# A change to a kernel

A Trainium2 kernel in raw Bass. Each change is traced through the code before it is run; then its result is given, and at the end why.

## The inputs

From the reference program:

~~~python
kernel_name = 'mk_decoder_postln_d1_seqx_r4_7f9eba'
~~~

The reference program's inputs, by name, type and shape:

~~~text
x: float32 [32, 112, 256]
ctx_1024: float32 [32, 375, 256]
mask_BxSxS2_ff0: float32 [32, 112, 375]
L0_attn_norm1_w: float32 [256]
L0_attn_in_proj_w: float32 [1064, 256]
L0_attn_conv_w: float32 [544, 1, 4]
L0_attn_conv_b: float32 [544]
L0_attn_A_param: float32 [8, 16]
L0_attn_dt_bias: float32 [8]
L0_attn_D_skip: float32 [8]
L0_attn_out_proj_w: float32 [256, 512]
L0_attn_out_proj_b: float32 [256]
L0_attn_norm2_w: float32 [256]
L0_attn_fc1_w: float32 [1024, 256]
L0_attn_fc1_b: float32 [1024]
L0_attn_fc2_w: float32 [256, 1024]
L0_attn_fc2_b: float32 [256]
L0_xattn_ln_g: float32 [256]
L0_xattn_ln_b: float32 [256]
L0_xattn_cln_g: float32 [256]
L0_xattn_cln_b: float32 [256]
L0_xattn_Wq: float32 [256, 1024]
L0_xattn_Wkv: float32 [256, 128]
L0_xattn_Wout: float32 [1024, 256]
L0_xattn_W1: float32 [256, 2048]
L0_xattn_W2: float32 [1024, 256]
L0_ffn_w1: float32 [1024, 256]
L0_ffn_b1: float32 [1024]
L0_ffn_w2: float32 [256, 1024]
L0_ffn_b2: float32 [256]
~~~

## The kernel

This version passes the check below. Parts that the changes do not touch are left out, as marked.

~~~python
from contextlib import ExitStack
import numpy as np
import concourse.bass as bass
from concourse import mybir
FP32 = mybir.dt.float32
INT32 = mybir.dt.int32
FP16 = mybir.dt.float16
FP8 = mybir.dt.float8e4
ALU = mybir.AluOpType
ACT = mybir.ActivationFunctionType
B, S, D = 32, 112, 256
J = 375
GB = 4
NG = B // GB
T = GB * S
KD = D // 128
# ... lines 17 to 20 left out
Q = 16
NQ = S // Q
HALF = Q // 2
HG = HM // 2
HID = 4 * D
KH = HID // 128
HA, DH = 16, 64
KA = HA * DH // 128
# ... lines 29 to 31 left out
XR = 3
# ... lines 33 to 35 left out
    def __init__(self, sem, per, first=0, apart=None):
        self.sem, self.per, self.first, self.apart = sem, per, first, apart
    def value(self, i, k):
        return i * self.per + (k + self.first)
def hold(eng, count, i, k=0, apart=None):
    v = count.value(i, k)
    if isinstance(v, int) and v <= 0:
        return
    eng.wait_ge(count.sem, v)
    if apart is not None:
        eng.sem_inc(apart, 1)
# ... lines 47 to 65 left out
        self.nc, self.at = nc, at
# ... lines 67 to 71 left out
def mixer(nc, ctx0, PS, ident, i_in, x_dram, xm_dram, bc_roots, w):
    sb = Arena(nc, SCAN_AT)
# ... lines 74 to 103 left out
    sb = Arena(nc, MIXED_AT)
    w_out = sb("w_out", [128, KI, D])
    ua = sb("m_u", [128, KI, T])
    X = sb("m_X", [S, XR, GB, D])
# ... lines 108 to 122 left out
    def count(name, per):
        return Count(ctx0.enter_context(nc.semaphore(name)), per)
    conv_b, n1w, n2w, fb1 = cols[:, 0:6], cols[:, 6:8], cols[:, 8:10], cols[:, 10:18]
# ... lines 126 to 185 left out
    def bank(n):
        return PS[:, n, :]
# ... lines 188 to 193 left out
    def token(i, b):
# ... lines 195 to 235 left out
    def tensor(pe, column_means):
# ... lines 237 to 288 left out
        def scan(i):
# ... lines 290 to 302 left out
            for b in range(GB):
# ... lines 304 to 307 left out
                for j in range(NQ):
                    rows, at = (j + 1) * Q, slice(j * HG * Q, (j + 1) * HG * Q)
                    for c in range(2):
                        for g in range(2):
                            part = slice(64 * g, 64 * g + 64)
# ... lines 313 to 351 left out
        def down(i, b0=0, b1=GB):
# ... lines 353 to 565 left out
    def vector(dve, mean_weights, centred):
# ... lines 567 to 609 left out
        def silu(i, m, src, dst):
            dve.wait_ge(a_th.sem, a_th.value(i, m + 1))
            dve.scalar_tensor_tensor(out=dst, in0=th[:, m % 2, :], scalar=1.0, in1=src, op0=ALU.add, op1=ALU.mult).then_inc(a_si.sem, 1)
# ... lines 613 to 625 left out
        def softplus(i):
# ... lines 627 to 630 left out
            for c in range(9, -1, -1):
                dve.wait_ge(a_dt.sem, a_dt.value(i, n))
                dve.scalar_tensor_tensor(out=Rs[:, :], in0=Rs[:, :], scalar=LOG1P[c], in1=ew, op0=ALU.add, op1=ALU.mult).then_inc(a_dt.sem, 1)
# ... lines 634 to 636 left out
            dve.tensor_tensor(D2[:, 1, :], Rs[:, :], relu, ALU.add).then_inc(a_dt.sem, 1)
        def factors(i, between=None):
# ... lines 639 to 644 left out
            dve.tensor_scalar(Rs[:, :], Rs[:, :], -1.0, 1.0, ALU.mult, ALU.add).then_inc(a_dt.sem, 1)
# ... lines 646 to 679 left out
        def scan(i):
            def gate(b):
                dve.wait_ge(b_y.sem, b_y.value(i, b + 1))
                dst = ua[:, :, b * S:(b + 1) * S]
                for k in range(KI):
                    dve.scalar_tensor_tensor(out=dst[:, k], in0=ua[:, k, b * S:(b + 1) * S], scalar=dskip[:, k:k + 1],
                                             in1=bank(4 + b % 2)[:, k * S:(k + 1) * S], op0=ALU.mult, op1=ALU.add).then_inc(b_yt.sem, 1)
# ... lines 687 to 694 left out
        def mixed_b(i):
            hold(dve, x_out[i % XR], i // XR)
            for c in range(2):
                dve.wait_ge(b_op.sem, b_op.value(i, 2 * c + 2))
                dst = x1[:, i % XR, 2 * c:2 * c + 2, :]
                dve.tensor_tensor(dst, bank(6 + c)[0:S, :].rearrange("p (b d) -> p b d", d=D), X[:, i % XR, 2 * c:2 * c + 2, :], ALU.add).then_inc(b_x1.sem, 1)
                dve.wait_ge(b_x1.sem, b_x1.value(i, 2 * c + 1))
                dve.tensor_tensor(dst, dst, bo[:, :].unsqueeze(1).to_broadcast([S, 2, D]), ALU.add).then_inc(b_x1.sem, 1)
        def result_b(i):
            def ready(b):
                if b % 2 == 0:
# ... lines 706 to 709 left out
                    dve.tensor_tensor(dst, bank(4 + c)[0:S, :].rearrange("p (b d) -> p b d", d=D), dst, ALU.add).then_inc(b_s.sem, 1)
# ... lines 711 to 774 left out
        def result_half(c):
# ... lines 776 to 778 left out
            dve.tensor_tensor(dst, bank(4 + c)[0:S, :].rearrange("p (b d) -> p b d", d=D), dst, ALU.add).then_inc(b_s.sem, 1)
# ... lines 780 to 787 left out
    def gpsimd(pool):
# ... lines 789 to 816 left out
        def right(i):
# ... lines 818 to 825 left out
            pool.tensor_tensor(Ej[:, :, :, :], f_lo, f_hi[:, 0:1].to_broadcast([128, 2, GB, NQ - 1]), ALU.mult).then_inc(a_R.sem, 1)
# ... lines 827 to 829 left out
            pool.tensor_tensor(Ej[:, :, :, :], Ej[:, :, :, :], Xj[:, :, :, :], ALU.add).then_inc(a_R.sem, 1)
# ... lines 831 to 842 left out
            for j in range(1, NQ):
# ... lines 844 to 851 left out
                pool.tensor_tensor(Rb[:, :, :, j * S:j * S + m], r1[:, :, :, 0:m], r2[:, :, :, 0:m], ALU.add).then_inc(a_R.sem, 1)
                n += 1
                pool.wait_ge(a_R.sem, a_R.value(i, n))
        def residuals_b(i):
            pool.wait_ge(b_nv.sem, b_nv.value(i, b_nv.per))
            for c in range(2):
                dst = x1[:, i % XR, 2 * c:2 * c + 2, :]
                pool.tensor_tensor(dst, dst, X[:, i % XR, 2 * c:2 * c + 2, :], ALU.add).then_inc(b_r.sem, 1)
                pool.wait_ge(b_r.sem, b_r.value(i, 2 * c + 1))
                pool.tensor_tensor(dst, dst, bf2[:, :].unsqueeze(1).to_broadcast([S, 2, D]), ALU.add).then_inc(b_r.sem, 1)
# ... lines 862 to 878 left out
ROWS = 128
# ... lines 880 to 900 stand in the diff
TH = GH * S
# ... lines 902 to 914 stand in the diff
    for n in range(KH):
# ... lines 916 to 924 stand in the diff
    tiles = [(kind, f) for f in range(KH) for kind in ("gate", "value")]
# ... lines 926 to 934 stand in the diff
AT_FIRST = schedule_first(AT)
START = [("token", 0), ("token", 1), ("mlp", 0), ("mlp", 1), ("query", 0), ("mlp", 2), ("query", 1), ("mlp", 3), ("query", 2),
         ("mlp", 4), ("query", 3), ("mlp", 5), ("query", 4), ("mlp", 6), ("kv", 0), ("query", 5), ("mlp", 7), ("query", 6), ("query", 7)]
# ... lines 938 to 956 stand in the diff
        self.last, _ = self.places([x for x in body if x not in AHEAD])
        self.base = [n0[k] - self.per[k] for k in range(SEATS)]
    def places(self, order):
        n, at = [0] * SEATS, {}
# ... lines 961 to 974 left out
def norm_stats(dve, i, src, bn, mv, done, width, k0=0, ready=lambda b: None):
# ... lines 976 to 978 left out
    for b in range(width):
        dve.wait_ge(done.sem, done.value(i, k0 + b + 1))
        dve.bn_aggr(mv[:, b, :], bn[:, b, :]).then_inc(done.sem, 1)
def norm_root(dve, i, mv, st, done, width, k0=0):
    v, y, t = st[:, 0:width], st[:, width:2 * width], st[:, 2 * width:3 * width]
    dve.wait_ge(done.sem, done.value(i, k0 + 2 * width))
    dve.tensor_scalar(v, mv[:, 0:width, 1], LN_EPS, None, ALU.add).then_inc(done.sem, 1)
    dve.wait_ge(done.sem, done.value(i, k0 + 2 * width + 1))
# ... lines 987 to 991 left out
def attention(nc, ctx0, PS, apart, ident, xm_dram, ctx_dram, ctx_turned, roots_dram, mask_dram, out_dram, w):
    sb = Arena(nc, ARENA_AT)
    cx = sb("x_cx", [JP, JT, D])
    cols = sb("x_cols", [128, 8])
    fb1 = sb("f_b1", [128, KH])
# ... lines 997 to 1002 left out
    X = sb("X", [S, XB, GB, D])
    wq = sb("x_wq", [128, KD, HA * DH])
    fb2 = sb("f_b2", [S, D])
    fw2q = sb("f_w2q", [128, KH, D], FP8)
    fb2q = sb("f_b2q", [S, D], FP16)
    xs = sb("x_xs", [S, GB, D])
    xn = sb("x_xn", [128, KD, T])
    qT = sb("x_qT", [128, GB, KA * S])
# ... lines 1011 to 1013 left out
    kT = sb("x_kT", [128, 2, J])
    vT = sb("x_vT", [128, JW])
    va = sb("x_va", [128, 2, JC, DH])
    mk = sb("x_mk", [ROWS, SLOT, J])
    pr = sb("x_pr", [ROWS, 2 * SLOT, JW])
# ... lines 1019 to 1026 stand in the diff
    hq = sb("f_hq", [128, KH, T], FP8)
    oT = sb("x_oT", [128, KD, T])
    fxn = sb("f_xn", [128, KD, T])
# ... lines 1030 to 1033 left out
    fw1 = sb("f_w1", [128, KD, HID])
    assert sb.at <= ARENA_END
    def count(name, per, first=0):
        return Count(ctx0.enter_context(nc.semaphore(name)), per, first, apart)
# ... lines 1038 to 1048 left out
    s_q = count("f_q", 0)
    l_cx = count("x_lcx", 16 * GB)
# ... lines 1051 to 1057 stand in the diff
    w_mean = count("w_mean", 0)
    w_done = count("w_done", 0)
    l_mk = [count(f"x_lmk{n}", 16 * STEPS // SLOT) for n in range(SLOT)]
    full = [count(f"x_full{n}", 0) for n in range(SEATS)]
# ... lines 1062 to 1067 left out
    h_s = count("h_s", U)
    h_m = count("h_m", U)
    h_e = count("h_e", U)
# ... lines 1071 to 1078 stand in the diff
    f_s = count("f_s", 2, 1)
    f_ln = count("f_ln", LN)
    f_out = count("f_out", 16, 1)
    t_o = count("t_o", KD)
    t_oT = count("t_oT", KD)
# ... lines 1084 to 1087 left out
    t_fx = count("t_fx", 1)
    t_up = count("t_up", KH)
    t_hq = count("t_hq", KH)
    t_dn = count("t_dn", 1)
    t_s = count("t_s", 1)
    t_fl = count("t_fl", HLN)
    t_out = count("t_out", 16)
    def bank(n):
        return PS[:, n, :]
    def token(ap, i, b):
        return ap[:, i % XB, b, :]
    def vacant(eng, it, piece):
        k, n = seats.before(it, piece)
        if n > 0:
            eng.wait_ge(free[k].sem, n)
        return bank(MISC[k]), full[k].sem
    def filled(eng, it, piece):
        k, n = seats.before(it, piece)
        eng.wait_ge(full[k].sem, n + 1)
        return bank(MISC[k]), free[k].sem
    def emptied(eng, it, piece):
        k, n = seats.before(it, piece)
# ... lines 1110 to 1127 stand in the diff
        return i - 1 if b == 0 else i
    def early_loads(sp):
# ... lines 1130 to 1141 left out
    def centred(dve):
        dve.wait_ge(w_mean.sem, 1)
        for k in range(KD):
            dve.scalar_tensor_tensor(out=wkv[:, k, :], in0=wkv[:, k, :], scalar=cg[:, k:k + 1], in1=bank(4)[:, 0:2 * DH],
                                     op0=ALU.mult, op1=ALU.subtract).then_inc(w_done.sem, 1)
# ... lines 1147 to 1153 stand in the diff
        def contexts(i, b):
# ... lines 1155 to 1178 stand in the diff
        def roots_in(i, b):
            sp.wait_ge(l_rs.sem, l_rs.value(i, 16 * (b + 1)))
            sp.dma_start(rb[:, :], roots_dram[:, :].rearrange("p t -> (p t)").unsqueeze(0).to_broadcast([128, J])).then_inc(l_rb.sem, 16)
        def tokens_in(i):
            sp.dma_start(X[:, i % XB, :, :], xm_dram[i * GB:(i + 1) * GB, :, :].rearrange("b s d -> s b d")).then_inc(l_x[i % XB].sem, 16)
        def group(it, first=False, last=False):
            for p in range(STEPS):
                if p == 13 and not first and not last:
                    sp.wait_ge(o_s.sem, o_s.value(it, 0))
                    tokens_in(it + 1)
                if p + 3 < STEPS:
# ... lines 1190 to 1197 stand in the diff
                    tokens_out(LAST)
                if first and p == MLP_NORM + 4:
# ... lines 1200 to 1214 left out
                    if g + (n + 1) // GB < NG:
                        contexts(g + (n + 1) // GB, (n + 1) % GB)
# ... lines 1217 to 1223 stand in the diff
            sp.wait_ge(f_ln.sem, f_ln.value(i, LN))
            sp.dma_start(out_dram[i * GB:(i + 1) * GB, :, :].rearrange("b s d -> s b d"), so[:, :, :]).then_inc(f_out.sem, 16)
# ... lines 1226 to 1239 left out
        sp.dma_start(w1[:, :, :], w["x_w1"]).then_inc(l_w1.sem, 16)
        roots_out(0, 0)
# ... lines 1242 to 1253 stand in the diff
            sp.dma_start(out_dram[b0:b0 + GH, :, :].rearrange("b s d -> s b d"), xs[:, pair_of(h), :]).then_inc(t_out.sem, 16)
        sp.wait_ge(f_out.sem, f_out.value(NG - 1, 0))
        sp.wait_ge(t_out.sem, t_out.value(2, 0))
    def gpsimd(pool):
        pool.wait_ge(l_w2.sem, 2 * 16)
# ... lines 1259 to 1306 stand in the diff
                last = pe.matmul(to[:, 0:T], weights[:, k, at:at + 128], moving[:, k, :], start=(k == 0), stop=(k == KD - 1))
            last.then_inc(done, 1)
        def tokens(it, piece, src):
            to, done = vacant(pe, it, piece)
# ... lines 1311 to 1314 left out
        def part(it, piece):
            kind, n = piece[0], piece[-1]
            if kind == "out":
                out_part(it, piece[1], n)
# ... lines 1319 to 1325 stand in the diff
                        at = (b % 2) * D + c * 128
                        last = pe.transpose(to[0:S, at:at + 128], oT[:, c, b * S:(b + 1) * S], ident[:, :])
# ... lines 1328 to 1350 left out
            elif kind == "down":
# ... lines 1352 to 1354 left out
                to, done = vacant(pe, it, piece)
# ... lines 1356 to 1360 left out
            elif kind == "kv":
                pe.wait_ge(c_ln.sem, c_ln.value(held_by(it, n), CLN * (n + 1)))
                to, done = vacant(pe, it, piece)
# ... lines 1364 to 1366 left out
        def group(it, first=False, last=False):
            for p in range(STEPS):
# ... lines 1369 to 1395 stand in the diff
                last = pe.matmul(end_bank(h, c), lhs, rhs, start=(m == 0), stop=(m == KA + KH - 1))
            if k1 == KA + KH:
                last.then_inc(t_o.sem, 1)
        def end_back(h):
            pe.wait_ge(t_oT.sem, t_oT.value(h, KD))
# ... lines 1401 to 1414 stand in the diff
                    at = k * TH + b * S
                    last = pe.transpose(to[:, at:at + S], xs[:, GH * h + b, k * 128:(k + 1) * 128], ident[0:S, 0:S])
            last.then_inc(t_ft.sem, 1)
        def end_up(h, n0, n1):
            if n0 == 0:
                pe.wait_ge(t_fx.sem, t_fx.value(h, 1))
# ... lines 1421 to 1447 stand in the diff
            if first and p == W1_AT and slot == "X":
# ... lines 1449 to 1454 left out
        for piece in START:
# ... lines 1456 to 1462 left out
        group(0, first=True)
# ... lines 1464 to 1467 left out
        for it in range(1, NG - 1):
# ... lines 1469 to 1482 stand in the diff
    def scalar(act, mlp):
        def exps(i, p):
            for e in range(2):
                k = 2 * (p % SLOT) + e
                act.wait_ge(h_m.sem, h_m.value(i, 2 * p + e + 1))
                act.activation(pr[:, k, 0:J], pr[:, k, 0:J], ACT.Exp, scale=-1.0, bias=mx[:, k:k + 1], accum_out=sums[:, k:k + 1]).then_inc(h_e.sem, 1)
        def scaled(i, p):
            k = 2 * (p % SLOT)
# ... lines 1491 to 1504 stand in the diff
                src, done = filled(act, it, piece)
                if it >= 0:
                    emptied(act, it, ("value", KH - 1))
                act.activation(xn[:, n, :], src[:, 0:T], ACT.Identity, scale=ln_g[:, n:n + 1], bias=ln_b[:, n:n + 1]).then_inc(done, 1)
            elif kind == "query":
# ... lines 1510 to 1512 left out
                act.activation(qT[:, :, n * S:(n + 1) * S], src[:, 0:T].rearrange("p (b s) -> p b s", s=S), ACT.Copy,
                               scale=float(DH) ** -0.5).then_inc(done, 1)
            elif kind == "gate":
                src, _ = filled(act, it, piece)
# ... lines 1517 to 1521 left out
            elif kind == "ftoken":
                src, done = filled(act, it, piece)
                act.activation(fxn[:, n, :], src[:, 0:T], ACT.Copy).then_inc(done, 1)
            elif kind == "up":
# ... lines 1526 to 1528 left out
                act.activation(hq[:, n, :], src[:, 0:T], ACT.Relu, bias=fb1[:, n:n + 1], saturate=False).then_inc(done, 1)
            elif kind == "kv":
                src, done = filled(act, it, piece)
                hold(act, h_s, held_by(it, n), 2 * NP * (n - 1))
# ... lines 1533 to 1539 stand in the diff
                act.activation(oT[:, piece[1], :], src[:, 0:T], ACT.Copy).then_inc(done, 1)
        def parts(it, p, slot, first, last):
            for piece in (AT_FIRST if first else AT)[p, slot]:
                if not (first and piece in BEHIND) and not (last and piece in AHEAD):
# ... lines 1544 to 1554 stand in the diff
                    end_out(0, p - (STEPS - 2))
        def end_out(h, c):
            if h == 0 and c == 0:
                filled(act, NG - 1, ("back", 1))
            act.wait_ge(t_o.sem, t_o.value(h, c + 1))
# ... lines 1560 to 1572 stand in the diff
            if piece[0] == "mlp":
# ... lines 1574 to 1576 left out
        group(0, first=True)
        act.wait_ge(l_up.sem, 2 * 16)
        for it in range(1, NG - 1):
# ... lines 1580 to 1591 stand in the diff
        x_bn, c_bn, o_bn, f_bn = (bn[:, GB * n:GB * n + GB, :] for n in range(4))
        x_mv, c_mv, o_mv, f_mv = (mv[:, GB * n:GB * n + GB, :] for n in range(4))
        x_st, c_st, o_st, f_st = (st[:, 16 * n:16 * n + 12] for n in range(4))
        def highest(i, p):
            k = 2 * (p % SLOT)
            dve.wait_ge(l_mk[p % SLOT].sem, l_mk[p % SLOT].value(i, 16 * (p // SLOT + 1)))
            for e in range(2):
# ... lines 1599 to 1619 stand in the diff
                dve.wait_ge(l_cx.sem, l_cx.value(i, 16 * (b + 1)))
# ... lines 1621 to 1654 left out
        def part(it, piece):
            kind, n = piece[0], piece[-1]
            if kind == "gate":
# ... lines 1658 to 1661 left out
                dve.scalar_tensor_tensor(out=ff[:, n, :], in0=th[:, n % 2, :], scalar=1.0, in1=src[:, 0:T], op0=ALU.add, op1=ALU.mult).then_inc(done, 1)
# ... lines 1663 to 1666 left out
            elif kind == "kv":
                src, _ = filled(dve, it, piece)
                dve.tensor_scalar(vT[DH:2 * DH, 0:J], src[DH:2 * DH, 0:J], kvb[DH:2 * DH, :], None, ALU.add).then_inc(c_v.sem, 1)
                dve.wait_ge(c_v.sem, c_v.value(held_by(it, n), n + 1))
                last = n - 1 if n > 0 else GB - 1
                if held_by(it, n) > 0 or n > 0:
                    at = held_by(it, n) if n > 0 else held_by(it, n) - 1
                    dve.wait_ge(l_va[last % 2].sem, l_va[last % 2].value(at, VPARTS * 16 * (last // 2 + 1)))
                dve.transpose(vT[0:DH, :], vT[DH:2 * DH, :]).then_inc(c_t.sem, 1)
            elif kind == "back":
# ... lines 1677 to 1680 left out
                dve.tensor_tensor(so[:, 2 * n:2 * n + 2, :], src[0:S, :].rearrange("p (b d) -> p b d", d=D), X[:, i % XB, 2 * n:2 * n + 2, :], ALU.add).then_inc(done, 1)
                emptied(dve, it, piece)
                dve.sem_inc(o_s.sem, 1)
            elif kind == "down":
# ... lines 1685 to 1687 left out
                dve.tensor_tensor(o, src[0:S, :].rearrange("p (b d) -> p b d", d=D), fb2q[:, :].unsqueeze(1).to_broadcast([S, 2, D]), ALU.add).then_inc(done, 1)
                emptied(dve, it, piece)
                dve.tensor_tensor(so[:, 2 * n:2 * n + 2, :], o, so[:, 2 * n:2 * n + 2, :], ALU.add).then_inc(f_s.sem, 1)
        def end_back(h):
            dve.wait_ge(t_bk.sem, t_bk.value(h, 1))
            dve.tensor_tensor(xs[:, pair_of(h), :], bank(6)[0:S, :].rearrange("p (b d) -> p b d", d=D), X[:, (NG - 1) % XB, pair_of(h), :], ALU.add).then_inc(t_so.sem, 1)
            dve.wait_ge(t_so.sem, t_so.value(h, 1))
        def end_norm(h, stage):
# ... lines 1696 to 1700 left out
            else:
                norm_apply(dve, lambda b: xs[:, GH * h + b, :], lambda b: xs[:, GH * h + b, :], mv_h, st_h, t_ln, GH)
# ... lines 1703 to 1709 stand in the diff
            bn_h, mv_h, st_h = f_bn[0:S, pair_of(h), :], f_mv[0:S, pair_of(h), :], f_st[0:S, 6 * h:6 * h + 6]
            norm_stats(dve, h, lambda b: xs[:, GH * h + b, :], bn_h, mv_h, t_fl, GH)
            norm_root(dve, h, mv_h, st_h, t_fl, GH)
            norm_apply(dve, lambda b: xs[:, GH * h + b, :], lambda b: xs[:, GH * h + b, :], mv_h, st_h, t_fl, GH)
        def parts(it, p, slot, first, last):
            for piece in (AT_FIRST if first else AT)[p, slot]:
                if not (first and piece in BEHIND) and not (last and piece in AHEAD):
                    part(it, piece)
        def group(it, first=False, last=False):
# ... lines 1719 to 1727 stand in the diff
                at = TOKENS_FIRST if first else TOKENS
# ... lines 1729 to 1738 left out
                if first and p == 5:
                    dve.wait_ge(l_down.sem, 2 * 16)
                    dve.tensor_copy(fw2q[:, :, :], fw2, saturate=False).then_inc(s_q.sem, 1)
                    dve.tensor_copy(fb2q[:, :], fb2[:, :]).then_inc(s_q.sem, 1)
                    dve.wait_ge(s_q.sem, 2)
                parts(it, p, "X", first, last)
                parts(it, p, "Y", first, last)
                if not first and p in RESULT:
# ... lines 1747 to 1752 stand in the diff
        dve.sem_inc(f_out.sem, f_out.first)
# ... lines 1754 to 1766 left out
        group(0, first=True)
# ... lines 1768 to 1784 stand in the diff
    xm = nc.dram_tensor("x_mixed", (B, S, D), FP32, kind="Internal").ap()
    bc_roots = nc.dram_tensor("bc_roots", (S, 2 * GB), FP32, kind="Internal").ap()
    roots = nc.dram_tensor("context_roots", (JP, JT), FP32, kind="Internal").ap()
    with ExitStack() as ctx:
# ... lines 1789 to 1792 left out
        PS = ctx.enter_context(nc.psum_tensor("ps", [128, 8, 512], FP32))
# ... lines 1794 to 1797 left out
        def _(sp):
            att[0](sp, mix[0](sp, att[5]))
        @block.tensor
        def _(pe):
            att[1](pe, mix[1](pe, att[6]))
        @block.scalar
        def _(act):
            att[2](act, mix[2](act))
        @block.vector
        def _(dve):
            att[3](dve, mix[3](dve, att[7], att[8]))
        @block.gpsimd
        def _(pool):
            mix[4](pool)
            att[4](pool)
def lay_out(inp):
# ... lines 1814 to 1819 left out
    def rows(a):
# ... lines 1821 to 1857 left out
def kernel(**inputs):
# ... lines 1859 to 1868 left out
    turned = given("context_turned", context.transpose(0, 2, 1))
# ... lines 1870 to 1875 left out
~~~

## The check

Each version is built for the chip and then run in the instruction-level simulator with its race detector on. The run must end, and the outputs must be finite and agree with the reference within bounds. A version can fail by a data race, a semaphore race, a deadlock, NaN or inf, wrong values, a read of memory that it has not written, or a refusal by the build. The simulator fills memory that was never written with NaN and refuses most reads of bytes that still belong to an earlier tile.

## Change 1, to the kernel above

~~~diff
--- before.py
+++ after.py
@@ -880,21 +880,22 @@
 NP = HA // 2 * S // ROWS
 STEPS = GB * NP
 U = 2 * STEPS
-NV = 4
-NB = 2
 SLOT = 4
-MISC = (6, 7, 5)
+MISC = (6, 7)
 SEATS = len(MISC)
 XB = 2
-RESULT, TOKENS, TOKENS_FIRST, FINAL = (12, 13, 16), (20, 23, 24), (16, 17, 20), {STEPS - 2: (0,), STEPS - 1: (1, 2)}
+RESULT, TOKENS, TOKENS_FIRST, FINAL = (11, 12, 13), (17, 20, 23), (16, 17, 20), {STEPS - 2: (0,), STEPS - 1: (1, 2)}
 BLK = 32
 RB = ROWS // BLK
-JC = 3
-JW = RB * JC * BLK
-LAG = 5
-PARTS = RB * RB
+JC = 12
+JW = JC * BLK
+AHEAD_BY = 2
+RING = NP + AHEAD_BY
+V_AT, V_TAKEN = (1, 2), 3
+V_BANKS = (2, 3, 4, 5)
+UP_BANKS = (0, 2, 3, 4)
 CONTEXT = (0, 1, 4)
-VPARTS = DH // BLK * RB
+VPARTS = RB * DH // BLK
 CROOT = 2 * JT + 1 + RSQRT
 CLN = CROOT + KD
 GH = GB // 2
@@ -902,13 +903,15 @@
 HLN = 3 * GH + 1 + RSQRT
 def schedule():
     at = {(p, s): [] for p in range(STEPS) for s in "XY"}
+    for n in range(QUERIES, KA):
+        at[n - QUERIES, "X"].append(("query", n))
     for n, p in enumerate(OUT_AT):
-        at[p, "Y"].append(("out", n // 4, n % 4))
+        at[p, "Y"].append(("out", n // KA, n % KA))
     for n, s in enumerate("XY"):
         at[11, s].append(("back", n))
         at[17, s].append(("ftoken", n))
         at[25 + n, "Y"].append(("down", n))
-        at[26, s].append(("token", n))
+        at[25, s].append(("token", n))
     for f in range(KH):
         at[GATE_AT[f], "X"].append(("gate", f))
         at[VALUE_AT[f], "Y"].append(("value", f))
@@ -916,9 +919,8 @@
         at[UP_AT[n], "Y"].append(("up", n))
     for b in range(GB):
         at[(b - 1) % GB * NP + NP - 2, "X"].insert(0, ("kv", b))
-    at[STEPS - 1, "Y"] += [("query", n) for n in range(QUERIES)]
-    for n in range(QUERIES, KA):
-        at[n - QUERIES, "X"].append(("query", n))
+    for n in range(QUERIES):
+        at[STEPS - 1 - (n == 0), "Y"].append(("query", n))
     return at
 def schedule_first(at):
     first = {place: [piece for piece in at[place] if piece[0] not in ("gate", "value")] for place in at}
@@ -926,9 +928,9 @@
     for n, piece in enumerate(tiles):
         first[W1_AT + n * 7 // 8, "Y"].append(piece)
     return first
-OUT_AT = (0, 3, 5, 6, 7, 8, 9, 10)
-GATE_AT, VALUE_AT = (9, 11, 13, 14, 15, 16, 17, 20), (10, 12, 13, 14, 16, 17, 19, 21)
-UP_AT = (18, 19, 20, 21, 22, 23, 23, 24)
+OUT_AT = (0, 0, 3, 3, 4, 5, 5, 6, 6, 7, 7, 7, 8, 9, 10, 10)
+GATE_AT, VALUE_AT = (11, 12, 13, 14, 15, 17, 19, 20), (11, 12, 13, 14, 16, 17, 19, 20)
+UP_AT = (18, 18, 21, 21, 22, 23, 24, 24)
 W1_AT = 10
 QUERIES = 3
 AT = schedule()
@@ -938,19 +940,19 @@
 STARTED = [piece for piece in START if piece[0] != "mlp"]
 AHEAD = [piece for piece in STARTED if piece[0] != "query" or piece[1] < QUERIES]
 MLP_DOWN, MLP_SUM, MLP_ROOT, MLP_NORM = (0, 1, 2, 3), (2, 4), 10, 12
-BEHIND = ([("out", c, n) for c in range(KD) for n in range(4)] + [("back", 0), ("back", 1), ("ftoken", 0), ("ftoken", 1)]
+BEHIND = ([("out", c, n) for c in range(KD) for n in range(KA)] + [("back", 0), ("back", 1), ("ftoken", 0), ("ftoken", 1)]
           + [("up", n) for n in range(KH)] + [("down", 0), ("down", 1)] + [("query", n) for n in range(QUERIES, KA)])
 def seat(piece):
     if piece[0] in ("gate", "value"):
         return int(piece[0] == "value")
     if piece[0] == "out":
-        return 2
-    if piece[0] == "kv":
-        return 2 if piece[1] != 1 else 0
+        return 1 - piece[1]
+    if piece[0] == "kv" or piece[0] == "query" and piece[1] >= QUERIES:
+        return 0
     return piece[-1] % 2
 class Seats:
     def __init__(self):
-        body, opening = ([x for p in range(STEPS) for s in "XY" for x in at[p, s] if x[0] != "out" or x[2] == 3] for at in (AT, AT_FIRST))
+        body, opening = ([x for p in range(STEPS) for s in "XY" for x in at[p, s] if x[0] != "out" or x[2] == KA - 1] for at in (AT, AT_FIRST))
         self.start, _ = self.places(STARTED)
         self.first, n0 = self.places([("start",) + x for x in STARTED] + [x for x in opening if x not in BEHIND])
         self.body, self.per = self.places(body)
@@ -1019,8 +1021,7 @@
     mx = sb("x_mx", [ROWS, 2 * SLOT])
     sums = sb("x_sum", [ROWS, 2 * SLOT])
     rc = sb("x_rc", [ROWS, 2 * SLOT])
-    blocks = [sb(f"x_blk{n}", [ROWS, JW * 2 * width]) for n, width in enumerate((NV, NP - NV))]
-    pT = sb("x_pT", [128, JW * 2 * NV])
+    blocks = sb("x_blk", [ROWS, RING, 2, JC, BLK])
     OT = [sb("x_OT0", [128, GB, KA * S])]
     w1 = sb("x_w1", [128, KD, 2 * HID])
     th = sb("x_th", [128, 2, T])
@@ -1051,7 +1052,6 @@
     l_ct = count("x_lct", 16 * GB)
     l_va = [count(f"x_lva{n}", VPARTS * 16 * GB // 2) for n in range(2)]
     c_t = count("c_t", GB)
-    l_pt = count("x_lpt", 16 * PARTS * NB * GB)
     l_rs = count("x_lrs", 16 * GB)
     l_rb = count("x_lrb", 16 * GB)
     w_col = count("w_col", 0)
@@ -1071,8 +1071,8 @@
     h_r = count("h_r", STEPS)
     h_n = count("h_n", U)
     h_t = count("h_t", U)
-    h_o = count("h_o", NB * GB)
-    o_c = count("o_c", 2 * GB)
+    h_o = count("h_o", GB)
+    o_c = count("o_c", RB * GB)
     o_s = count("o_s", 2)
     o_ff = count("o_ff", 1)
     o_ln = count("o_ln", LN)
@@ -1110,18 +1110,19 @@
         eng.wait_ge(free[k].sem, n + 1)
     def back(i, p, n):
         return (i, p - n) if p >= n else (i - 1, p - n + STEPS)
-    def batch(p):
-        return p // NP * NB + p % NP // NV
-    def width_of(n):
-        return 2 * (NV if n % 2 == 0 else NP - NV)
+    def tile_of(p):
+        b, n = divmod(p, NP)
+        return (n + NP - AHEAD_BY * (b % 2)) % NP
+    def place_of(p):
+        return tile_of(p) + AHEAD_BY * (p // NP % 2)
     def half(ap, h):
         return ap[..., h * TH:(h + 1) * TH]
     def pair_of(h):
         return slice(GH * h, GH * h + GH)
     def end_bank(h, c):
         if h == 0:
-            return bank(5)[:, c * TH:(c + 1) * TH]
-        return bank((5, 7)[c])[:, 0:TH]
+            return bank((5, 4)[c])[:, 0:TH]
+        return bank((7, 1)[c])[:, 0:TH]
     def held_by(it, b):
         return it + 1 if b == 0 else it
     def made_in(i, b):
@@ -1147,7 +1148,7 @@
         dve.tensor_copy(kvb[:, :], bank(4)[:, 2 * DH:2 * DH + 1]).then_inc(w_done.sem, 1)
     def sync(sp, mlp):
         def masks(i, p):
-            b, r = divmod(p, NP)
+            b, r = p // NP, tile_of(p)
             hold(sp, h_m, i, 2 * (p - SLOT) + 2)
             src = mask_dram[i * GB + b, Q * r:Q * r + ROWS, :]
             sp.dma_start(mk[:, p % SLOT, :], src).then_inc(l_mk[p % SLOT].sem, 16)
@@ -1155,24 +1156,13 @@
             sp.dma_start(cx[:, :, :], ctx_dram[i * GB + b, :, :].rearrange("(p t) d -> p t d", p=JP)).then_inc(l_cx.sem, 16)
         def turned_in(i, b):
             sp.dma_start(cT[:, :, :], ctx_turned[i * GB + b, :, :].rearrange("(k p) j -> p k j", p=128)).then_inc(l_ct.sem, 16)
-        def values_in(i, b):
+        def values(i, b):
             sp.wait_ge(c_t.sem, c_t.value(i, b + 1))
-            hold(sp, h_o, i, NB * (b - 1))
-            for k in range(DH // BLK):
-                for q in range(RB):
-                    sp.dma_start(va[BLK * q:BLK * q + BLK, b % 2, :, BLK * k:BLK * k + BLK],
-                                 vT[BLK * k:BLK * k + BLK, q * JC * BLK:(q + 1) * JC * BLK].rearrange("p (t d) -> p t d", d=BLK)).then_inc(l_va[b % 2].sem, 16)
-        def turned_across(i, p):
-            if p % NP not in (NV - 1, NP - 1):
-                return
-            n = batch(p)
-            part = JC * BLK * width_of(n)
-            sp.wait_ge(h_t.sem, h_t.value(i, 2 * p + 2))
-            hold(sp, h_o, i, n)
-            for r in range(RB):
-                for q in range(RB):
-                    sp.dma_start(pT[BLK * q:BLK * q + BLK, r * part:(r + 1) * part],
-                                 blocks[n % 2][BLK * r:BLK * r + BLK, q * part:(q + 1) * part]).then_inc(l_pt.sem, 16)
+            hold(sp, h_o, i, b - 1)
+            for a in range(RB):
+                for k in range(DH // BLK):
+                    sp.dma_start(va[BLK * a:BLK * a + BLK, b % 2, :, BLK * k:BLK * k + BLK],
+                                 vT[BLK * k:BLK * k + BLK, :].rearrange("p (c x) -> p c x", x=BLK)).then_inc(l_va[b % 2].sem, 16)
         def roots_out(i, b):
             sp.wait_ge(c_ln.sem, c_ln.value(i, CLN * b + CROOT))
             sp.dma_start(roots_dram[:, :], st[0:JP, 16 + JT:16 + 2 * JT]).then_inc(l_rs.sem, 16)
@@ -1190,8 +1180,6 @@
                     masks(it, p + 3)
                 elif not last:
                     masks(it + 1, p + 3 - STEPS)
-                if p >= 3 or not first:
-                    turned_across(*back(it, p, 3))
                 if first and p == 3:
                     tokens_out(LAST - 1)
                 if first and p == MLP_NORM + 2:
@@ -1217,7 +1205,7 @@
                 if r == 3:
                     roots_in(g, n)
                 if r == NP - 1:
-                    values_in(g, n)
+                    values(g, n)
             if not first:
                 result(it - 1)
         def result(i):
@@ -1242,12 +1230,11 @@
         contexts(0, 1)
         roots_in(0, 0)
         tokens_out(LAST - 2)
-        values_in(0, 0)
+        values(0, 0)
         group(0, first=True)
         for it in range(1, NG - 1):
             group(it)
         group(NG - 1, last=True)
-        turned_across(NG - 1, STEPS - 1)
         for h in range(2):
             b0 = (NG - 1) * GB + GH * h
             sp.wait_ge(t_fl.sem, t_fl.value(h, HLN))
@@ -1259,48 +1246,44 @@
         pool.tensor_scalar(w2[:, :, :], w2[:, :, :], 0.5, None, ALU.mult).then_inc(s_half.sem, 1)
     def tensor(pe, mlp):
         def scores(i, p):
-            b, r = divmod(p, NP)
+            b, r = p // NP, tile_of(p)
             for n in range(2) if p == 0 else (p + 1,) if p < NP else ():
                 emptied(pe, i - 1 if n < QUERIES or i == 0 else i, ("query", n))
-            if r == 0:
+            if p % NP == 0:
                 emptied(pe, made_in(i, b), ("kv", b))
-            hold(pe, h_m, i, 2 * p - 2)
+            hold(pe, h_m, i, 2 * p)
             for e in range(2):
                 rows = slice(DH * e, DH * e + DH)
-                pe.matmul(bank(2 * (p % 2) + e)[:, 0:J], qT[rows, b, r * ROWS:(r + 1) * ROWS], kT[rows, b % 2, :], start=True, stop=True).then_inc(h_s.sem, 1)
-        def times_v(i, p):
-            b, r = divmod(p, NP)
-            if r not in (NV - 1, NP - 1):
-                return
-            m = batch(p)
-            pe.wait_ge(l_pt.sem, l_pt.value(i, 16 * PARTS * (m + 1)))
-            if r == NV - 1:
+                pe.matmul(bank(e)[:, 0:J], qT[rows, b, r * ROWS:(r + 1) * ROWS], kT[rows, b % 2, :], start=True, stop=True).then_inc(h_s.sem, 1)
+        def times_v(i, b, part):
+            if part == 0:
                 pe.wait_ge(l_va[b % 2].sem, l_va[b % 2].value(i, VPARTS * 16 * (b // 2 + 1)))
-                hold(pe, o_c, i, 2 * b)
-            else:
-                pe.wait_ge(o_c.sem, o_c.value(i, 2 * b + 1))
-            n = r % NV + 1
-            turned = pT[:, 0:JW * width_of(m)].rearrange("p (r t w b) -> p r t w b", r=RB, t=JC, b=BLK)
-            for t in range(JC):
-                for e in range(2):
-                    last = pe.matmul(bank(4)[DH * e:DH * e + DH, 0:n * ROWS], va[:, b % 2, t, :], turned[:, :, t, e::2, :].rearrange("p r n b -> p n r b"),
-                                     start=(t == 0), stop=(t == JC - 1))
-            last.then_inc(h_o.sem, 1)
+                pe.wait_ge(h_t.sem, h_t.value(i, 2 * NP * (b + 1)))
+                hold(pe, o_c, i, RB * b)
+            places = slice(AHEAD_BY * (b % 2), AHEAD_BY * (b % 2) + NP)
+            for c in range(JC // len(V_AT) * part, JC // len(V_AT) * (part + 1)):
+                for a in range(RB):
+                    rows = slice(BLK * a, BLK * a + BLK)
+                    for e in range(2):
+                        last = pe.matmul(bank(V_BANKS[a])[DH * e:DH * e + DH, 0:NP * BLK], va[rows, b % 2, c, :], blocks[rows, places, e, c, :],
+                                         start=(c == 0), stop=(c == JC - 1))
+            if part == len(V_AT) - 1:
+                last.then_inc(h_o.sem, 1)
         def out_part(it, c, n):
             if n == 0:
                 emptied(pe, it - 1, ("value", KH - 1))
-                to, _ = vacant(pe, it, ("out", c, 3))
-            if c == 0 and n == 2:
+                vacant(pe, it, ("out", c, KA - 1))
+            if c == 0 and n == KA // 2:
                 pe.wait_ge(o_c.sem, o_c.value(it, 0))
-            to = bank(MISC[2])
-            for m in range(4 * n, 4 * n + 4):
+            to, done = bank(MISC[seat(("out", c))]), full[seat(("out", c))].sem
+            for m in range(2 * n, 2 * n + 2):
                 k, at = m % KA, slice(c * 128, (c + 1) * 128)
                 lhs, rhs = (w2[:, k, at], ff[:, k, :]) if m < KH else (wo[:, k, at], OT[(it - 1) % 2][:, :, k * S:(k + 1) * S])
                 last = pe.matmul(to[:, 0:T], lhs, rhs, start=(m == 0), stop=(m == KA + KH - 1))
-            if c == KD - 1 and n == 1:
+            if c == KD - 1 and n == KA // 2 - 1:
                 last.then_inc(o_ff.sem, 1)
-            if n == 3:
-                last.then_inc(full[2].sem, 1)
+            if n == KA - 1:
+                last.then_inc(done, 1)
         def up_tile(it, piece, weights, at, moving):
             to, done = vacant(pe, it, piece)
             for k in range(KD):
@@ -1319,7 +1302,7 @@
             elif kind == "back":
                 if n == 0:
                     for c in range(KD):
-                        emptied(pe, it, ("out", c, 3))
+                        emptied(pe, it, ("out", c, KA - 1))
                 to, done = vacant(pe, it, piece)
                 for b in (2 * n, 2 * n + 1):
                     for c in range(KD):
@@ -1369,27 +1352,26 @@
                 scores(it, p)
                 if first and p == 6:
                     result_taken(LAST)
-                if p >= LAG or not first:
-                    times_v(*back(it, p, LAG))
                 parts(it, p, "X", first, last)
+                if p % NP in V_AT and (p >= NP or not first):
+                    i, at = back(it, p, NP)
+                    times_v(i, at // NP, V_AT.index(p % NP))
                 parts(it, p, "Y", first, last)
                 if first and p in MLP_DOWN:
-                    if p == MLP_DOWN[2]:
-                        emptied(pe, -1, ("kv", 0))
                     down_token(MLP_DOWN.index(p))
-                if last and p >= 23:
+                if last and p >= STEPS - 3:
                     early(p)
         def end_out(h, c, k0, k1):
             if h == 0 and c == 0 and k0 == 0:
                 emptied(pe, NG - 1, ("value", KH - 1))
-                emptied(pe, NG - 1, ("kv", 3))
+                pe.wait_ge(o_c.sem, o_c.value(NG - 1, RB * (GB - 1)))
             elif h == 1 and k0 == 0:
                 if c == 0:
-                    pe.wait_ge(t_oT.sem, t_oT.value(0, KD))
+                    emptied(pe, NG - 1, ("down", 1))
                 else:
-                    emptied(pe, NG - 1, ("down", 1))
-            if k0 == KH:
-                pe.wait_ge(o_c.sem, o_c.value(NG - 1, 2 * GH * (h + 1)))
+                    pe.wait_ge(h_m.sem, h_m.value(NG - 1, U))
+            if h == 1 and k0 == KH:
+                pe.wait_ge(o_c.sem, o_c.value(NG - 1, RB * GB))
             for m in range(k0, k1):
                 k, at = m % KA, slice(c * 128, (c + 1) * 128)
                 lhs, rhs = (w2[:, k, at], half(ff[:, k, :], h)) if m < KH else (wo[:, k, at], OT[(NG - 1) % 2][:, pair_of(h), k * S:(k + 1) * S])
@@ -1401,14 +1383,14 @@
             if h == 0:
                 emptied(pe, NG - 1, ("down", 0))
             else:
-                pe.wait_ge(t_s.sem, t_s.value(0, 1))
+                pe.wait_ge(t_fx.sem, t_fx.value(0, 1))
             for b in range(GH):
                 for c in range(KD):
                     at = b * D + c * 128
                     last = pe.transpose(bank(6)[0:S, at:at + 128], oT[:, c, (GH * h + b) * S:(GH * h + b + 1) * S], ident[:, :])
             last.then_inc(t_bk.sem, 1)
         def end_turn(h):
-            to = bank((6, 5)[h])
+            to = bank(6)
             pe.wait_ge(t_ln.sem, t_ln.value(h, HLN))
             for k in range(KD):
                 for b in range(GH):
@@ -1421,27 +1403,26 @@
             for n in range(n0, n1):
                 if h == 0 and n == 0:
                     pe.wait_ge(h_m.sem, h_m.value(NG - 1, U))
-                if KH * h + n >= 4:
-                    pe.wait_ge(t_hq.sem, t_hq.value(h, n - 3))
+                if h == 0 and n == 1:
+                    pe.wait_ge(o_c.sem, o_c.value(NG - 1, RB * GB))
+                if KH * h + n >= len(UP_BANKS):
+                    pe.wait_ge(t_hq.sem, t_hq.value(h, n + 1 - len(UP_BANKS)))
                 for k in range(KD):
-                    last = pe.matmul(bank(n % 4)[:, 0:TH], fw1[:, k, n * 128:(n + 1) * 128], half(fxn[:, k, :], h), start=(k == 0), stop=(k == KD - 1))
+                    last = pe.matmul(bank(UP_BANKS[n % len(UP_BANKS)])[:, 0:TH], fw1[:, k, n * 128:(n + 1) * 128], half(fxn[:, k, :], h), start=(k == 0), stop=(k == KD - 1))
                 last.then_inc(t_up.sem, 1)
         def end_down(h):
             pe.wait_ge(t_hq.sem, t_hq.value(h, KH))
             for b in range(GH):
                 at = (GH * h + b) * S
                 for k in range(KH):
-                    last = pe.matmul(bank((6, 7)[h])[0:S, b * D:(b + 1) * D], hq[:, k, at:at + S], fw2q[:, k, :], start=(k == 0), stop=(k == KH - 1))
+                    last = pe.matmul(bank((7, 1)[h])[0:S, b * D:(b + 1) * D], hq[:, k, at:at + S], fw2q[:, k, :], start=(k == 0), stop=(k == KH - 1))
             last.then_inc(t_dn.sem, 1)
         def early(p):
-            if p == 23:
-                end_out(0, 0, 0, KH)
-            elif p == 24:
-                end_out(0, 0, KH, KH + KA)
-                end_out(0, 1, 0, KH)
-            elif p == 25:
-                end_out(0, 1, KH, KH + KA)
-            elif p == 27:
+            if p == STEPS - 3:
+                end_out(0, 0, 0, KH + KA)
+            elif p == STEPS - 2:
+                end_out(0, 1, 0, KH + KA)
+            else:
                 end_back(0)
                 end_out(1, 0, 0, KH)
         def parts(it, p, slot, first, last):
@@ -1469,14 +1450,16 @@
             group(it)
         group(NG - 1, last=True)
         end_out(1, 1, 0, KH)
-        times_v(NG - 1, STEPS - 4)
+        for part in range(len(V_AT)):
+            times_v(NG - 1, GB - 1, part)
         end_turn(0)
-        end_up(0, 0, KH)
-        end_down(0)
-        times_v(NG - 1, STEPS - 1)
+        end_up(0, 0, 2)
         for c in range(KD):
             end_out(1, c, KH, KH + KA)
+        end_up(0, 2, 5)
         end_back(1)
+        end_up(0, 5, KH)
+        end_down(0)
         end_turn(1)
         end_up(1, 0, KH)
         end_down(1)
@@ -1491,14 +1474,13 @@
             act.wait_ge(h_r.sem, h_r.value(i, p + 1))
             for e in range(2):
                 act.activation(pr[:, k + e, 0:J], pr[:, k + e, 0:J], ACT.Copy, scale=rc[:, k + e:k + e + 1]).then_inc(h_n.sem, 1)
-        def heads_out(i, p):
-            b, r = divmod(p, NP)
-            if r == 3 and b == 0 and i >= 2:
-                filled(act, i - 1, ("out", KD - 1, 3))
-            if r in (3, NP - 1):
-                at, n = (0, 4 * ROWS) if r == 3 else (4 * ROWS, (NP - 4) * ROWS)
-                act.wait_ge(h_o.sem, h_o.value(i, batch(p) + 1))
-                act.activation(OT[i % 2][:, b, at:at + n], bank(4)[:, 0:n], ACT.Copy).then_inc(o_c.sem, 1)
+        def heads_out(i, b):
+            if b == 0 and i >= 2:
+                filled(act, i - 1, ("out", KD - 1, KA - 1))
+            act.wait_ge(h_o.sem, h_o.value(i, b + 1))
+            for a in range(RB):
+                act.activation(OT[i % 2][:, b, :].rearrange("p (r a x) -> p r a x", a=RB, x=BLK)[:, :, a, :],
+                               bank(V_BANKS[a])[:, 0:NP * BLK].rearrange("p (r x) -> p r x", x=BLK), ACT.Copy).then_inc(o_c.sem, 1)
         def part(it, piece):
             kind, n = piece[0], piece[-1]
             if kind == "token":
@@ -1533,7 +1515,7 @@
                 act.activation(kT[0:DH, n % 2, :], src[0:DH, 0:J], ACT.Identity, bias=kvb[0:DH, :])
                 act.wait_ge(c_v.sem, c_v.value(held_by(it, n), n + 1))
                 act.activation(kT[DH:2 * DH, n % 2, :], src[0:DH, 0:J], ACT.Identity, bias=kvb[0:DH, :]).then_inc(done, 1)
-            elif kind == "out" and n == 3:
+            elif kind == "out" and n == KA - 1:
                 src, done = filled(act, it, piece)
                 if piece[1] == 0 and it > 1:
                     filled(act, it - 1, ("back", 1))
@@ -1544,11 +1526,12 @@
                     part(it, piece)
         def group(it, first=False, last=False):
             for p in range(STEPS):
-                exps(it, p)
                 if p >= 1 or not first:
                     scaled(*back(it, p, 1))
-                if p >= LAG or not first:
-                    heads_out(*back(it, p, LAG))
+                exps(it, p)
+                if p % NP == V_TAKEN and (p >= NP or not first):
+                    i, at = back(it, p, NP)
+                    heads_out(i, at // NP)
                 parts(it, p, "X", first, last)
                 parts(it, p, "Y", first, last)
                 if last and p >= STEPS - 2:
@@ -1560,13 +1543,13 @@
             act.activation(half(oT[:, c, :], h), end_bank(h, c), ACT.Copy).then_inc(t_oT.sem, 1)
         def end_turned(h):
             act.wait_ge(t_ft.sem, t_ft.value(h, 1))
-            act.activation(half(fxn[:, :, :], h), bank((6, 5)[h])[:, 0:KD * TH].rearrange("p (k t) -> p k t", k=KD), ACT.Copy).then_inc(t_fx.sem, 1)
+            act.activation(half(fxn[:, :, :], h), bank(6)[:, 0:KD * TH].rearrange("p (k t) -> p k t", k=KD), ACT.Copy).then_inc(t_fx.sem, 1)
         def end_up(h, n0, n1):
             for n in range(n0, n1):
                 if h == 0 and n == 0:
                     filled(act, NG - 1, ("down", 1))
                 act.wait_ge(t_up.sem, t_up.value(h, n + 1))
-                act.activation(half(hq[:, n, :], h), bank(n % 4)[:, 0:TH], ACT.Relu, bias=fb1[:, n:n + 1], saturate=False).then_inc(t_hq.sem, 1)
+                act.activation(half(hq[:, n, :], h), bank(UP_BANKS[n % len(UP_BANKS)])[:, 0:TH], ACT.Relu, bias=fb1[:, n:n + 1], saturate=False).then_inc(t_hq.sem, 1)
         act.wait_ge(l_kv.sem, 2 * 16)
         act.wait_ge(w_done.sem, KD + 1)
         for piece in START:
@@ -1580,12 +1563,12 @@
             group(it)
         group(NG - 1, last=True)
         scaled(NG - 1, STEPS - 1)
-        heads_out(NG - 1, STEPS - 4)
+        heads_out(NG - 1, GB - 1)
         end_turned(0)
-        end_up(0, 0, KH)
-        heads_out(NG - 1, STEPS - 1)
+        end_up(0, 0, 2)
         for c in range(KD):
             end_out(1, c)
+        end_up(0, 2, KH)
         end_turned(1)
         end_up(1, 0, KH)
     def vector(dve, mlp):
@@ -1599,21 +1582,18 @@
                 u = 2 * p + e
                 dve.wait_ge(h_s.sem, h_s.value(i, u + 1))
                 hold(dve, h_t, i, u + 1 - 2 * SLOT)
-                dve.tensor_tensor_reduce(pr[:, k + e, 0:J], bank(2 * (p % 2) + e)[:, 0:J], mk[:, p % SLOT, :], -1.0, 3.0e38, ALU.add, ALU.min,
+                dve.tensor_tensor_reduce(pr[:, k + e, 0:J], bank(e)[:, 0:J], mk[:, p % SLOT, :], -1.0, 3.0e38, ALU.add, ALU.min,
                                          mx[:, k + e:k + e + 1]).then_inc(h_m.sem, 1)
         def divide(i, p):
             k = 2 * (p % SLOT)
             dve.wait_ge(h_e.sem, h_e.value(i, 2 * p + 2))
             dve.reciprocal(rc[:, k:k + 2], sums[:, k:k + 2]).then_inc(h_r.sem, 1)
         def turn(i, p):
-            n, r = batch(p), p % NP
-            w = width_of(n)
-            if r in (0, NV):
-                hold(dve, l_pt, i, 16 * PARTS * (n - 1))
-            to = blocks[n % 2][:, :].rearrange("p (c w b) -> p c w b", w=w, b=BLK)
+            if p % NP == AHEAD_BY:
+                hold(dve, h_o, i, p // NP)
             for e in range(2):
                 dve.wait_ge(h_n.sem, h_n.value(i, 2 * p + e + 1))
-                dve.transpose(to[:, :, 2 * (r % NV) + e, :], pr[:, 2 * (p % SLOT) + e, :].rearrange("p (c b) -> p c b", b=BLK)).then_inc(h_t.sem, 1)
+                dve.transpose(blocks[:, place_of(p), e, :, :].rearrange("p c x -> p (c x)"), pr[:, 2 * (p % SLOT) + e, :]).then_inc(h_t.sem, 1)
         def context_norm(it, b, stage):
             i = held_by(it, b)
             if stage == 0:
@@ -1703,7 +1683,7 @@
         def end_down(h):
             dve.wait_ge(t_dn.sem, t_dn.value(h, 1))
             o = oq[:, pair_of(h), :]
-            dve.tensor_tensor(o, bank((6, 7)[h])[0:S, :].rearrange("p (b d) -> p b d", d=D), fb2q[:, :].unsqueeze(1).to_broadcast([S, GH, D]), ALU.add).then_inc(t_s.sem, 1)
+            dve.tensor_tensor(o, bank((7, 1)[h])[0:S, :].rearrange("p (b d) -> p b d", d=D), fb2q[:, :].unsqueeze(1).to_broadcast([S, GH, D]), ALU.add).then_inc(t_s.sem, 1)
             dve.wait_ge(t_s.sem, t_s.value(2 * h, 1))
             dve.tensor_tensor(xs[:, pair_of(h), :], o, xs[:, pair_of(h), :], ALU.add).then_inc(t_s.sem, 1)
             dve.wait_ge(t_s.sem, t_s.value(2 * h, 2))
@@ -1719,9 +1699,7 @@
             for p in range(STEPS):
                 highest(it, p)
                 if p >= 1 or not first:
-                    divide(*back(it, p, 1))
-                if p >= 2 or not first:
-                    turn(*back(it, p, 2))
+                    turn(*back(it, p, 1))
                 b, r = divmod(p, NP)
                 if r in CONTEXT and not (last and b == GB - 1) and not (first and p == 0):
                     context_norm(it, (b + 1) % GB, CONTEXT.index(r))
@@ -1747,6 +1725,7 @@
                     result_norm(it - 1, RESULT.index(p))
                 for stage in FINAL.get(p, ()) if not first else ():
                     final_norm(it - 1, stage)
+                divide(it, p)
         dve.memset(vT[DH:2 * DH, J:JW], 0.0)
         dve.memset(pr[:, :, J:JW], 0.0)
         dve.sem_inc(f_s.sem, f_s.first)
@@ -1768,17 +1747,15 @@
         for it in range(1, NG - 1):
             group(it)
         group(NG - 1, last=True)
-        turn(NG - 1, STEPS - 2)
+        turn(NG - 1, STEPS - 1)
         end_back(0)
-        divide(NG - 1, STEPS - 1)
         end_norm(0, 0)
-        turn(NG - 1, STEPS - 1)
         end_norm(0, 1)
         end_norm(0, 2)
-        end_down(0)
         end_back(1)
         for stage in range(3):
             end_norm(1, stage)
+        end_down(0)
         end_down(1)
     return sync, tensor, scalar, vector, gpsimd, early_loads, column_means, mean_weights, centred
 def program(nc, x, ctx_dram, ctx_turned, mask_dram, w, out):
~~~

### Trace

1. The hunks in order.
- Constants: MISC drops bank 5. JC becomes 12 and JW stays 384. RING=9, V_AT=(1,2), V_TAKEN=3. V_BANKS and UP_BANKS are new.
- Schedules: queries, `out` (16 parts), gate, value, up, token, and stage steps move.
- `seat`: out c goes to 1-c; kv and late queries go to seat 0.
- Buffers: `x_blk` [128,9,2,12,32] replaces two blocks and pT; `x_va` grows through JC.
- Semaphores: l_pt goes; h_o has 4 per group and o_c 16.
- `tile_of`, `place_of` and `end_bank` are new or changed.
- Sync: masks take `tile_of`, `values` replaces `values_in`, `turned_across` goes.
- Tensor: scores use banks 0 and 1 only, `times_v` uses 32-row tiles, `out_part` and the tail are rewritten.
- Scalar: scaled runs before exps, heads_out copies per bank.
- Vector: turn lags by 1, divide ends the step, the tail is reordered.

2. Ring places. NP=7, STEPS=28. Even b: `tile_of` gives 0..6, places 0..6. Odd b: n=0,1 give tiles 5,6 at places 7,8, then tiles 0..4 at places 2..6. Could a turn overwrite places that the previous batch's matmul still reads? Batch b's first two turns touch only the two places outside batch b-1's seven. At n=2, `hold(dve, h_o, i, p // NP)` asks for 4i+b, so batch b-1 is read. Places 7,8 in b=3 were last read by b=1, and the hold in b=2 asked for 4i+2. The wrap from b=3 to b=0 keeps parity, since GB=4 is even.

3. Layout. The block transpose gives blocks[32a+y, place, e, c, x] = pr[32a+x, 32c+y], so partition 32a+y holds key 32c+y. The vT transpose gives vT[32k+y, 32c+x] = value dim 32k+x at key 32c+y, and `values` copies it to va[32a+y, b%2, c, 32k+x]. Keys match for each a. Output column (r,x) of bank V_BANKS[a] is row 128r+32a+x; heads_out writes `"p (r a x)"` at a. Correct. Operands: K=32 at start 0/32/64/96, M=64 at 0 or 64, N=224, within a bank. The Trainium skill's TensorE page allows those starts. Padding 375..383 is zeroed by the two memsets.

4. Do row tiles meet in one bank? The PSUM page warns that TensorE writes of different row tiles into one bank × quadrant collide. Here each a has its own bank, and e=0,1 lie in different quadrants. `start=(c == 0)` therefore clears only its own group. Part 0 covers c 0..5, part 1 covers 6..11 with stop at 11.

5. Counts. VPARTS=8 and `values` issues 4·2=8 DMAs. Its hold 4i+b-1 frees va slot b%2 from batch b-2. times_v waits for h_t 56i+14(b+1) and o_c 16i+4b; heads_out adds 4 per batch. out_part at m=8 waits o_c 16·it, meaning all heads of it-1.

6. Step order, batch b. turn of 7b+6 runs at DVE step 7b+7; PE parts run at 7b+8 and 7b+9; ACT copies at 7b+10; the turn that holds h_o is at DVE 7b+10, after highest. PE 7b+9 needs nothing from DVE 7b+10. Does divide at the end of step p starve ACT? ACT's step p asks for divide(p-1) only, then exps(p) and its parts, and DVE's parts(p) need nothing after that. No cycle.

7. Scores. At p=0 the hold is 56i, at p it is 56i+2p, so both reads of step p-1 are over before banks 0,1 are rewritten. Queries: tile p in b=0 needs query p+1, made at step p-2 or ahead. Overwriting qT: query 0 at step 26 touches tile 0, scored at 23 in b=3; query 1 touches tiles 0,1 (24), query 2 touches 1,2 (25). Query 3 comes in the next group. The rotated order leaves this safe.

8. Seats. out 0 holds bank 7 for steps 0..6; seat 1 has no other piece there (late queries and kv 1 are seat 0). out 1 holds bank 6 from 6Y to 10Y; kv 1 is at 5X and gate 0 at 11X. `vacant` is counted at the last part, but nothing in that seat lies between. m runs 2n..2n+1, so 16 tiles in total, and o_ff follows m=7 of c=1, before gate 0 at 11. Seats of `("start",)+x` are worked out in left-out lines 961-974; kv already had a seat other than n%2 there.

9. Norm chain: back at 11, result stages 11,12,13, ftoken 17, up 18..24, down 25,26, final 26,27. tokens_in at 13 waits for o_s 2·it, from back at 11; token stages 17,20,23 come before token at 25, and value 7 is at 20 (23 in the first group).

10. First group. The mixer's result_half reads banks 4,5 at DVE steps 2,4, and `times_v` first writes the V banks at step 8 after h_t ≥ 14, which DVE raises later. The removed `emptied(pe, -1, ("kv", 0))` guarded bank 5, which kv no longer uses.

11. Tail, PE. At p=25 end_out(0,0) writes bank 5 after o_c 12 (batch 2 copied, OT pair 0 ready). p=26 writes bank 4. p=27: end_back(0) waits t_oT for both, so the final times_v may reuse banks 4,5. end_out(1,0) takes bank 7 after down 1; end_out(1,1) takes bank 1 after h_m U. end_up n=0 uses bank 0, n=1 bank 2 after o_c 16; with four banks, waits are `n - 3`, and for h=1,n=0 that is 5, matching h=0,n=4. end_out(1,*) at KH also waits o_c 16.

12. Tail, order. end_back(1) waits t_oT(1) and t_fx(0), so bank 6 has been read. end_down(0) on bank 7 and end_down(1) on bank 1 follow that t_oT wait. ACT: end_up(0,0,2), end_out(1,c), end_up(0,2,8); PE n=6 needs t_hq 3, which follows end_out(1,c), already issued. DVE: turn(27), end_back(0), norms, end_back(1), norms, end_down(0): PE's end_turn(1) needs t_ln(1), which does not wait for end_down. No cycle.

13. Space: old blocks and pT 12288+9216+12288=33792 B, now 27648; va goes 1536 to 6144. Net -1536 B. However, mk, pr, mx and their neighbours move up 4608 B, and the mixer's arena at MIXED_AT is still live in the first steps. Could pr now touch a mixer buffer? The arena constants are left out (lines 47 to 65), so this stays unresolved and is not a shown fault.

14. DMA and slots: rc, sums and mx with four slots are reused after the turn of p-4, by the `h_t` hold in highest. vT is rewritten only after the l_va wait.

15. Weighing: no printed line leads to a fault. The riskiest new access is the DVE write into the ring beside PE's reads, closed by `hold(dve, h_o, i, p // NP)`; reuse of banks 4,5 in the tail is closed by the t_oT wait in end_back(0). The remaining doubt is the shifted arena against unseen mixer addresses. The forecast is a pass.

Verdict before the run: it passes the check (chance of passing: 77 in 100).

### Result

The version passed the check. It also gave the right result on a Trainium2 chip.

## Why change 1 passed

A near version failed with a data race:

~~~text
PsumBankConflict: PSUM bank conflict (core 0): Activation READ(ps) and the earlier PE WRITE(ps) both use PSUM bank 5, partitions 0-31, and nothing orders them: the earlier instruction is PE instruction #6761 and engine Activation is only synchronized with PE instructions through #6738.
Prior Instruction I-9293 :  PE Matmult out=[dt.float32@ps_set+2784:[[4096, 128], [1, 224]]] in=[dt.float32@x_ff_112_set+2688:[[3584, 128], [1, 224]], dt.float32@x_w2_133_set+1664:[[2048, 128], [1, 128]]] start_tensor_calc=False stop_tensor_calc=False tile_size=(128, 128) tile_position=(0, 0) 
[cut]
~~~

From that version to this one:

~~~diff
--- before.py
+++ after.py
@@ -1122,5 +1122,5 @@
     def end_bank(h, c):
         if h == 0:
-            return bank(5)[:, c * TH:(c + 1) * TH]
+            return bank((5, 4)[c])[:, 0:TH]
         return bank((7, 1)[c])[:, 0:TH]
     def held_by(it, b):
~~~

The place most easily broken is the tail's first half. In the near version both parts of `end_bank(0, c)` lay in bank 5, 224 columns each. PE fills c=0 at p=25 and c=1 at p=26. ScalarE reads c=0 in its step 26 after `act.wait_ge(t_o.sem, t_o.value(h, c + 1))`, which says nothing of the c=1 matmuls.

The message fits. Offset 2784 is 5·512+224, so bank 5, c=1. The offsets 2688 = 6·448 and 1664 = 6·256+128 give m=6 of `end_out(0, 1, ...)`. The reader is likely the c=0 copy, since the message does not name its operands. Disjoint columns do not help: the PSUM page counts a collision by bank × quadrant.

`return bank((5, 4)[c])[:, 0:TH]` puts c=1 in bank 4. The last `times_v` rewrites both banks only after `pe.wait_ge(t_oT.sem, t_oT.value(h, KD))` in `end_back(0)`, and their earlier V results are drained by the `RB * (GB - 1)` wait.

The kernel before the change also had both parts in bank 5. There PE finished c=1 at p=25, and `exps(26)`, ahead of ScalarE's first read, waited through `h_m` on scores issued after it. This change moved c=1 to p=26, behind those scores. The near version was not run on a chip.

The trace in hindsight. Step 11 is nearest: it places c=0 in bank 5 and c=1 in bank 4 and closes their reuse with t_oT. It never asks whether ScalarE's read of c=0 meets PE's writes of c=1, which is the risk the near version shows.

Step 14 is false: "vT is rewritten only after the l_va wait". `dve.tensor_scalar(vT[DH:2 * DH, 0:J], ...)` runs before that wait; only the transpose into `vT[0:DH, :]`, the half the DMAs read, comes after it.

Step 8 rested partly on left-out `places` lines and step 13 on left-out arena addresses. The pass settles both doubts for the simulator, and the chip run gave the right result.

To carry over. When matmuls move to a later step, check whether another engine's read of the same PSUM bank was ordered only by a wait between the old and new places; disjoint columns of one bank still need that order.
